# A change to a kernel

A Trainium2 kernel in Tile. Each change is traced through the code before it is run; then its result is given, and at the end why.

## The inputs

From the reference program:

~~~python
kernel_name = 'mk_flamingo_gated_d4_seqx_r8_0dbdb7'
~~~

The reference program's inputs, by name, type and shape:

~~~text
x: float32 [2, 256, 256]
ctx_2048: float32 [2, 512, 256]
mask_BxS2_bk0: bool [2, 512]
g_xattn: float32 [4]
g_ffn: float32 [4]
L0_ffn_W_up: float32 [1024, 256]
L0_ffn_W_gate: float32 [1024, 256]
L0_ffn_W_down: float32 [256, 1024]
L1_xattn_Wq: float32 [256, 2048]
L1_xattn_Wk: float32 [256, 2048]
L1_xattn_Wv: float32 [256, 2048]
L1_xattn_Wo: float32 [2048, 256]
L1_ffn_w_gate_up: float32 [2048, 256]
L1_ffn_w_down: float32 [256, 1024]
L2_xattn_Wq: float32 [256, 256]
L2_xattn_Wg: float32 [256, 256]
L2_xattn_bg: float32 [256]
L2_xattn_Wkv: float32 [512, 256]
L2_xattn_Wo: float32 [256, 256]
L2_ffn_router_w: float32 [256, 8]
L2_ffn_gate_w: float32 [8, 256, 512]
L2_ffn_up_w: float32 [8, 256, 512]
L2_ffn_down_w: float32 [8, 512, 256]
L3_ffn_router: float32 [256, 8]
L3_ffn_w_up_gate: float32 [8, 256, 352]
L3_ffn_w_down: float32 [8, 176, 256]
L3_ffn_shared_w_up_gate: float32 [256, 1408]
L3_ffn_shared_w_down: float32 [704, 256]
~~~

## The kernel

This version passes the check below. Parts that the changes do not touch are left out, as marked.

~~~python
from collections import deque
from contextlib import ExitStack
from functools import partial
import concourse.bass as bass
import concourse.tile as tile
from concourse import mybir
from concourse.masks import make_identity
from concourse._compat import with_exitstack
F32 = mybir.dt.float32
F32R = mybir.dt.float32r
I32 = mybir.dt.int32
U8 = mybir.dt.uint8
AF = mybir.ActivationFunctionType
ALU = mybir.AluOpType
AX = mybir.AxisListType
P = 128
NT = 4
D = 256
T = NT * P
B = 2
M = 512
E = 8
WCOLS = 2048
WBUFS = 8
SLOTS = 12
BLK = 32
Q4, Q2 = 11, 15
QUADS = 6
CAP = 160
J = 704
JCH = [(i * P, min(P, J - i * P)) for i in range(6)]
FCH = [(i * P, P) for i in range(8)]
ICH2 = [(i * P, P) for i in range(4)]
ICH3 = [(0, 88), (88, 88)]
@with_exitstack
def flamingo(ctx: ExitStack, tc: tile.TileContext, a: dict, out: bass.AP):
    nc = tc.nc
    def pool(name, bufs, space=None):
        kw = {} if space is None else {"space": space}
        return ctx.enter_context(tc.tile_pool(name=name, bufs=bufs, **kw))
    const = pool("const", 1)
    q4 = pool("q4", Q4)
    q2 = pool("q2", Q2)
    q1 = pool("q1", 4)
    small = pool("small", 6)
    ps_tr = pool("ps_tr", 2, bass.MemoryType.PSUM)
    ps_acc = pool("ps_acc", 2, bass.MemoryType.PSUM)
    x = const.tile([P, NT, D], F32, name="x")
    ctx_nat = const.tile([P, B, 2, 2 * D], F32, name="ctx_nat")
    ctxT = const.tile([P, 2, B * M], F32, name="ctxT")
    graw = const.tile([P, 8], F32, name="graw")
    def load_context(queue, tile, b):
        if tile is ctx_nat:
            queue.dma_start(ctx_nat[:, b], a["ctx"][b * M : (b + 1) * M, :].rearrange("(h p r) d -> p h (r d)", p=P, r=2))
        else:
            queue.dma_start(ctxT[:, :, b * M : (b + 1) * M],
                            a["ctxT"][:, b * M : (b + 1) * M].rearrange("(k p) m -> p k m", p=P))
    def load_x(queue, b):
        queue.dma_start(x[:, 2 * b : 2 * b + 2, :], a["x"][b * 256 : (b + 1) * 256, :].rearrange("(n p) d -> p n d", p=P))
    load_x(nc.sync, 0)
    load_context(nc.scalar, ctx_nat, 0)
    load_context(nc.sync, ctxT, 0)
    load_x(nc.scalar, 1)
    load_context(nc.sync, ctx_nat, 1)
    nc.scalar.dma_start(graw[:, 0:4], a["g_xattn"].partition_broadcast(P))
    nc.scalar.dma_start(graw[:, 4:8], a["g_ffn"].partition_broadcast(P))
    load_context(nc.sync, ctxT, 1)
    slab = const.tile([P, SLOTS, WCOLS], F32, name="slab")
    def load(i, name):
        rows, cols = a[name].shape
        nc.sync.dma_start(slab[0:rows, i, 0:cols], a[name])
        return slab[0:rows, i, 0:cols]
    def load_group(g):
        w = slab[:, 2 * g : 2 * g + 2, :].rearrange("p s c -> p (s c)")
        nc.sync.dma_start(w, a["l1_all"][g])
        return ([w[:, i * 1024 : (i + 1) * 1024].rearrange("p (k c) -> p k c", k=2) for i in range(3)]
                + [w[:, 3072:4096].rearrange("p (h d) -> p h d", d=D)])
    l0_w = [load(10, "l0_up"), load(11, "l0_gate"), load(4, "l0_down")]
    l1_w = [load_group(0), load_group(1)]
    mask_words = const.tile([P, B * M // 4], I32, name="mask_words")
    nc.sync.dma_start(mask_words, a["mask"].partition_broadcast(P))
    mask_u8 = mask_words.bitcast(U8)
    bg = const.tile([P, 2], F32, name="bg")
    nc.sync.dma_start(bg, a["bg"])
    router2 = const.tile([P, 2, E], F32, name="router2")
    nc.sync.dma_start(router2, a["router2"].rearrange("(k p) e -> p k e", p=P))
    router3 = const.tile([P, 2, E], F32, name="router3")
    nc.sync.dma_start(router3, a["router3"].rearrange("(k p) e -> p k e", p=P))
    woT2 = const.tile([P, 2, D], F32, name="woT2")
    nc.sync.dma_start(woT2, a["woT2"].rearrange("(k p) e -> p k e", p=P))
    ident = const.tile([P, P], F32, name="ident")
    make_identity(nc, ident)
    ones = const.tile([P, P], F32, name="ones")
    nc.gpsimd.memset(ones, 1.0)
    before = const.tile([P, P], F32, name="before")
    nc.gpsimd.affine_select(out=before, in_=ones, compare_op=ALU.is_gt, fill=0.0, base=0,
                            pattern=[[1, P]], channel_multiplier=-1)
    same_head = const.tile([P, 8, 16], F32, name="same_head")
    blk = [[-16, 8], [0, 16]]
    nc.gpsimd.affine_select(out=same_head, in_=ones.rearrange("p (h c) -> p h c", c=16), compare_op=ALU.is_ge,
                            fill=0.0, base=0, pattern=blk, channel_multiplier=1)
    nc.gpsimd.affine_select(out=same_head, in_=same_head, compare_op=ALU.is_ge, fill=0.0, base=15,
                            pattern=[[16, 8], [0, 16]], channel_multiplier=-1)
    same_flat = same_head.rearrange("p h c -> p (h c)")
    par = const.tile([P, 2], F32, name="par")
    for i in range(2):
        nc.vector.reduce_sum(par[:, i : i + 1], same_head[:, i::2, 0], axis=AX.X)
    eps_ln = const.tile([P, 1], F32, name="eps_ln")
    nc.gpsimd.memset(eps_ln, 1e-5)
    less_half = const.tile([P, 1], F32, name="less_half")
    nc.gpsimd.memset(less_half, -0.5)
    eps_z = const.tile([P, 1], F32, name="eps_z")
    nc.gpsimd.memset(eps_z, 1e-6)
    rev = const.tile([P, NT, E], F32, name="rev")
    for e in range(E):
        nc.gpsimd.memset(rev[:, :, e : e + 1], float(E - e))
    base3 = const.tile([P, NT, E], F32, name="base3")
    for e in range(E):
        last_const = nc.gpsimd.memset(base3[:, :, e : e + 1], float(CAP * e))
    dram = pool("slots", 1, bass.MemoryType.DRAM)
    xg = dram.tile([E * CAP, D], F32, name="xg")
# ... lines 122 to 127 left out
    turn = [0]
    def evict(dst, src):
        turn[0] ^= 1
        if turn[0]:
# ... lines 132 to 135 left out
    def later(fn, lag=2):
        pending.append(fn)
        while len(pending) > lag:
            pending.popleft()()
    def flush():
        while pending:
            pending.popleft()()
    def norm_tile(n, xn, root=False):
        st = small.tile([P, 6], F32, tag="st", name="st", bufs=4)
        mv = small.tile([P, 2], F32, tag="mv", name="mv", bufs=4)
        rstd = small.tile([P, 1], F32, tag="rstd", name="rstd", bufs=4)
        nc.vector.bn_stats(st, x[:, n, :])
        nc.vector.bn_aggr(mv, st)
        if root:
            nc.scalar.activation(rstd, mv[:, 1:2], AF.Sqrt, bias=eps_ln)
            nc.vector.reciprocal(rstd, rstd)
        else:
            nc.gpsimd.tensor_tensor(rstd, mv[:, 1:2], eps_ln, ALU.add)
            nc.gpsimd.tensor_tensor(rstd, rstd, less_half, ALU.pow)
        nc.vector.tensor_scalar(xn[:, n, :], x[:, n, :], mv[:, 0:1], rstd, ALU.subtract, ALU.mult)
    def norm_tiles(take):
        xn = q4.tile([P, NT, D], F32, tag="q4", name="xn")
        for n in range(NT):
            norm_tile(n, xn)
            tr = ps_tr.tile([P, 2, P], F32, tag="tr", name="tr")
            for k in range(2):
                nc.tensor.transpose(tr[:, k, :], xn[:, n, k * P : (k + 1) * P], ident)
            take(n, tr)
        return xn
    def normed_T(keep=False):
        xT = q4.tile([P, 2, T], F32, tag="q4", name="xT")
        xn = norm_tiles(lambda n, tr: nc.scalar.copy(xT[:, :, n * P : (n + 1) * P], tr))
        return (xn, xT) if keep else xT
    def by_batch(chunks, split=2):
        for b in range(B):
            for ci in range(split):
                yield ci, chunks[ci], slice(b * 256, (b + 1) * 256)
        for ci in range(split, len(chunks)):
            yield ci, chunks[ci], slice(0, T)
    def mm(shape=None):
        return ps_mm.tile(shape or [P, 512], F32, tag="mm", name="mm")
    def chain(dst, pairs):
        for i, (lhsT, rhs) in enumerate(pairs):
            nc.tensor.matmul(dst, lhsT=lhsT, rhs=rhs, start=(i == 0), stop=(i == len(pairs) - 1))
    def add_to_x(n, acc, scalar, cols=slice(0, D)):
        return nc.vector.scalar_tensor_tensor(x[:, n, cols], acc, scalar, x[:, n, cols], ALU.mult, ALU.add)
    def behind(i, j, reason):
        tc.add_manual_dep(i.ins, j.ins.name, mybir.DependencyInfo(
            mybir.DependencyClass.NoSync, mybir.DependencyReason.DATA), reason=reason)
    def softmax_rows(scores, total):
        nmax = small.tile([P, 1], F32, tag="nmax", name="nmax")
        nc.vector.reduce_max(nmax, scores, axis=AX.X, negate=True)
        pr = q2.tile([P, M], F32, tag="q2", name="prob")
        nc.scalar.activation(pr, scores, AF.Exp, bias=nmax, accum_out=total)
        return pr
    def hidden(xT, chunks, act_w, lin_w, hT):
        ps = {}
        for ci, (off, sz), ts in by_batch(chunks):
            if ci not in ps:
                ps[ci] = mm(), mm()
            pa, pb = ps[ci]
            for w, p in ((act_w, pa), (lin_w, pb)):
                chain(p[:sz, ts], [(w(k, off, sz), xT[:, k, ts]) for k in range(2)])
            if ts.stop == T:
                s = q2.tile([P, T], F32, tag="q2", name="silu")
                nc.scalar.activation(s[:sz, :], pa[:sz, :], AF.Silu)
                nc.vector.tensor_mul(hT[ci // 2][:sz, ci % 2, :], s[:sz, :], pb[:sz, :])
    def down(hT, chunks, w, scalar):
        for n in range(NT):
            acc = ps_acc.tile([P, D], F32, tag="acc", name="acc")
            chain(acc, [(hT[ci // 2][:sz, ci % 2, n * P : (n + 1) * P], w(ci, sz)) for ci, (_, sz) in enumerate(chunks)])
            add_to_x(n, acc, scalar(n))
    def ternary_sum(w, last):
        part = small.tile([P, 1], F32, tag="tq", name="tq_part")
        i = nc.vector.tensor_reduce(part, w, AX.X, ALU.add, apply_absolute_value=True)
        for j in last[-1:]:
            behind(i, j, "the attention's evictions go first")
        return part
    def ternary_signs(w, part, last):
        tot = ps_tr.tile([P, D], F32, tag="tr", name="tot")
        i = nc.tensor.matmul(tot[:, 0:1], lhsT=ones, rhs=part, start=True, stop=True)
        behind(i, last[-1], "one turn of the array's tiling for both")
        last.append(i)
        sc = small.tile([P, 3], F32, tag="tq_sc", name="tq_sc", bufs=3)
        nc.vector.tensor_scalar(sc[:, 0:1], tot[:, 0:1], 1.0 / (1024 * D), 1e-8, ALU.mult, ALU.add)
        nc.vector.tensor_scalar_mul(sc[:, 1:2], sc[:, 0:1], 0.5)
        nc.vector.tensor_scalar_mul(sc[:, 2:3], sc[:, 0:1], -0.5)
        for i in range(2):
            wi = w[:, i * 1024 : (i + 1) * 1024]
            t = q4.tile([P, 1024], F32, tag="q4", name="tern")
            nc.gpsimd.tensor_scalar(t, wi, sc[:, 2:3], None, ALU.is_lt)
            signs.append(q4.tile([P, 1024], F32R, tag="q4", name="signs"))
            nc.vector.scalar_tensor_tensor(signs[-1], wi, sc[:, 1:2], t, ALU.is_gt, ALU.subtract)
        return sc[:, 0:1]
    signs = []
    def halves(hi, lo, v):
        top = q2.tile([P, T], F32, tag="q2", name="top")
        nc.vector.tensor_scalar(top.bitcast(I32), v.bitcast(I32), -4096, None, ALU.bitwise_and)
        nc.scalar.copy(hi, top)
        nc.gpsimd.tensor_sub(lo, v, top)
    all_r = const.tile([P, D], F32, name="all_r")
    all_t = const.tile([P, D], F32, name="all_t")
    nc.gpsimd.memset(all_r, 0.0)
    nc.gpsimd.memset(all_t, 0.0)
    xn = q4.tile([P, NT, D], F32, tag="q4", name="xn")
    qm = slab[:, 5, :].rearrange("p (n i d) -> p n i d", n=NT, i=2)
    for n in range(NT):
        norm_tile(n, xn, root=True)
        for i in range(2):
            nc.vector.tensor_scalar(qm[:, n, i, :], xn[:, n, :], par[:, i : i + 1], 0.25, ALU.mult, ALU.mult)
    nc.scalar.activation(tg, graw, AF.Tanh)
    vo = slab[:, 6:8, :].rearrange("p s (x h i c) -> p s x h i c", x=4, i=2, c=32)
    ctxT_rows = ctxT.rearrange("p k (b i r) -> p k b i r", b=B, r=2)
    for i in range(2):
        nc.vector.memset(vo[:, :, :, :, i, 16 - 16 * i : 32 - 16 * i], 1.0)
    for b in range(B):
        for c in range(4):
            rows = ctxT_rows[:, c % 2, b, :, c // 2].rearrange("p (h i c) -> p h i c", i=2, c=16)
            for i in range(2):
                j = nc.gpsimd.tensor_copy(vo[:, b, c, :, i, 16 * i : 16 * i + 16], rows[:, :, i, :])
                behind(j, last_const, "the constants do not wait for a load")
    swap = const.tile([P, P], F32, name="swap")
    id4, sw4 = (t.rearrange("p (j w c) -> p j w c", j=4, w=2) for t in (ident, swap))
    for w in range(2):
        nc.vector.tensor_copy(sw4[:, :, w, :], id4[:, :, 1 - w, :])
    scales = []
    l0_psum = ExitStack()
    banks = l0_psum.enter_context(tc.tile_pool(name="ps_l0", bufs=1, space=bass.MemoryType.PSUM)).tile([P, 4, 2, D], F32, name="banks")
    def l0_scores(b, hf, i, half):
        es = []
        for k in range(2):
            c = 2 * half + k
            for j in range(4):
# ... lines 269 to 281 stand in the diff
            c = 2 * half + k
            for j in range(4):
                last = nc.tensor.matmul(acc[32 * j : 32 * j + 32, :], lhsT=vo[:, b, c, 4 * hf + j, i, :],
                                        rhs=es[2 * k + j // 2][:, j % 2, :], start=(c == 0), stop=(c == 3))
                if k == 0 and j == 0:
                    behind(last, scored[-1], "scores and values in turn")
        valued.append(last)
        if half:
            for m, t in enumerate(mixed):
                ours = par[:, (i + m) % 2 : (i + m) % 2 + 1]
                if i == 0:
                    nc.vector.tensor_scalar_mul(t, acc, ours)
                else:
                    nc.vector.scalar_tensor_tensor(t, acc, ours, t, ALU.mult, ALU.add)
    def l0_finish(b, hf, mixed, part):
        n = 2 * b + hf
        num, den = mixed
        p = ps_tr.tile([P, D], F32, tag="tr", name="den")
        turn = nc.tensor.matmul(p, lhsT=swap, rhs=den, start=True, stop=True)
        behind(turn, valued[-1], "scores and values in turn")
        valued.append(turn)
        r = q1.tile([P, D], F32, tag="q1", name="r0")
        nc.vector.reciprocal(r, p)
        nc.gpsimd.tensor_add(all_t, all_t, den)
        nc.gpsimd.tensor_add(all_r, all_r, r)
        nc.vector.tensor_mul(num, num, r)
        ends.append(add_to_x(n, num, gx(0)))
        if part is not None:
            scales.append(ternary_signs(l0_w[n], part, valued))
    def quarter(n, mixed, part):
        for i in range(2):
            acc = ps_acc.tile([P, D], F32, tag="acc", name="acc")
            for half in range(2):
                b, hf = n // 2, n % 2
                es = l0_scores(b, hf, i, half)
                yield partial(l0_values, b, hf, i, half, es, acc, mixed)
    finish = None
    for n in range(NT):
        both = q2.tile([P, 2, D], F32, tag="q2", name="mixed")
        mixed = [both[:, m, :] for m in range(2)]
        part = ternary_sum(l0_w[n], ends) if n < 3 else None
        for step, values in enumerate(quarter(n, mixed, part)):
            flush()
            later(values)
            if step == 1 and finish:
                finish()
        finish = lambda n=n, mixed=mixed, part=part: l0_finish(n // 2, n % 2, mixed, part)
    flush()
    finish()
    l0_psum.close()
    ps_mm = pool("ps_mm", 4, bass.MemoryType.PSUM)
    HD = 128
    def l1_values_of(g):
        v = slab[:, 8 + 2 * (g % 2) : 10 + 2 * (g % 2), :].rearrange("p s (m c) -> p (s m) c", m=4)
        for mt in range(8):
            p = mm()
            chain(p, [(ctxT[:, k, mt * P : (mt + 1) * P], l1_w[g][2][:, k, :])
                      for k in range(2)])
            nc.scalar.copy(v[:, mt, :], p)
        return v
    def l1_keys_of(h):
        kT = q4.tile([P, B * M], F32, tag="q4", name="kT")
        for b in range(B):
            p = mm()
            chain(p, [(l1_w[h // 4][1][:, k, (h % 4) * HD : (h % 4 + 1) * HD], ctxT[:, k, b * M : (b + 1) * M])
                      for k in range(2)])
            nc.scalar.copy(kT[:, b * M : (b + 1) * M], p)
        return kT
    v_next = l1_values_of(0)
    def transposed(pr, dst, view=None):
        tr = ps_tr.tile([P, 4, P], F32, tag="tr", name="tr")
        for c in range(4):
            nc.tensor.transpose(tr[:, c, :], pr[:, c * P : (c + 1) * P] if view is None else view(pr, c), ident)
        evict(dst, tr)
    def dense_ffn(layer, act, lin, dn):
        xT = normed_T()
        aw = act.rearrange("p (k e) -> p k e", k=2)
        lw = lin.rearrange("p (k e) -> p k e", k=2)
        dw = dn.rearrange("p (c d) -> p c d", d=D)
        hT = [q4.tile([P, 2, T], F32, tag="q4", name="hT") for _ in range(4)]
        hidden(xT, FCH, lambda k, o, s: aw[:, k, o : o + s], lambda k, o, s: lw[:, k, o : o + s], hT)
        down(hT, FCH, lambda c, s: dw[:, c, :], lambda n: gf(layer))
    def ternary_ffn():
        xs = [q4.tile([P, 2, T], F32R, tag="q4", name="xs") for _ in range(2)]
        def split(n, tr):
            cols = slice(n * P, (n + 1) * P)
            top = q1.tile([P, 2, P], F32, tag="q1", name="topx")
            nc.vector.tensor_scalar(top.bitcast(I32), tr.bitcast(I32), -4096, None, ALU.bitwise_and)
            nc.scalar.copy(xs[0][:, :, cols], top)
            nc.vector.tensor_sub(xs[1][:, :, cols], tr, top)
        norm_tiles(split)
        s2 = small.tile([P, 1], F32, tag="s2", name="s2", bufs=1)
        nc.vector.tensor_mul(s2, scales[1], scales[2])
        nc.vector.tensor_mul(s2, s2, gf(0))
        outs = [ps_acc.tile([P, T], F32, tag="acc", name="outT") for _ in range(2)]
        def l0_down(c, h):
            w = signs[4 + c // 4].rearrange("p (c d) -> p c d", d=D)[:, c % 4, :]
            for dh in range(2):
                for i in range(2):
                    nc.tensor.matmul(outs[dh], lhsT=w[:, dh * P : (dh + 1) * P], rhs=h[:, i, :],
                                     start=(c == 0 and i == 0), stop=(c == 7 and i == 1))
        ps = {}
        for c, _, ts in by_batch(FCH):
            if c not in ps:
                ps[c] = mm(), mm()
            for w, p in zip((0, 2), ps[c]):
                chain(p[:, ts], [(signs[w + k][:, c * P : (c + 1) * P], h[:, k, ts]) for k in range(2) for h in xs])
            if ts.stop == T:
                s = q2.tile([P, T], F32, tag="q2", name="silu")
                nc.scalar.activation(s, ps[c][0], AF.Silu, scale=scales[0])
                nc.vector.tensor_mul(s, s, ps[c][1])
                h = q4.tile([P, 2, T], F32R, tag="q4", name="hT")
                halves(h[:, 0, :], h[:, 1, :], s)
                later(lambda c=c, h=h: l0_down(c, h), 1)
        flush()
        for dh in range(2):
            p = outs[dh]
            o = q2.tile([P, T], F32, tag="q2", name="o0")
            nc.scalar.copy(o, p)
            tr = ps_tr.tile([P, NT, P], F32, tag="tr", name="tr")
            for n in range(NT):
                nc.tensor.transpose(tr[:, n, :], o[:, n * P : (n + 1) * P], ident)
            cols = x[:, :, dh * P : (dh + 1) * P]
            nc.vector.scalar_tensor_tensor(cols, tr, s2, cols, ALU.mult, ALU.add)
    ternary_ffn()
    l1_w += [load_group(2), load_group(3)]
    keys = deque(l1_keys_of(h) for h in range(2))
    xT = normed_T()
    def l1_scores(b, qT, kT):
        cols = slice(b * 256, (b + 1) * 256)
        es = []
        for half in range(2):
# ... lines 414 to 417 left out
            e = q2.tile([P, 2, D], F32, tag="q2", name="e1")
            nc.scalar.activation(e, s, AF.Exp)
            es.append(e)
        t = q2.tile([P, 2, D], F32, tag="q2", name="t1")
        nc.vector.tensor_add(t, es[0], es[1])
        nc.vector.tensor_add(t[:, 0, :], t[:, 0, :], t[:, 1, :])
        return es, t
    def l1_attend(b, hl, v, es, t, oT):
        acc = ps_acc.tile([P, 2, D], F32, tag="acc", name="acc")
        chain(acc[:, 0, :], [(v[:, b * 4 + c, hl * HD : (hl + 1) * HD], es[c // 2][:, c % 2, :]) for c in range(4)])
        chain(acc[:, 1, :], [(ones, t[:, 0, :])])
        r = q1.tile([P, D], F32, tag="q1", name="r1")
        nc.vector.reciprocal(r, acc[:, 1, :])
# ... lines 431 to 433 left out
    def l1_out(g, oTs):
        wo = l1_w[g][3]
        for n in range(NT):
            acc = ps_acc.tile([P, D], F32, tag="acc", name="acc")
# ... lines 438 to 444 left out
    for g in range(4):
        v, oTs = v_next, []
        for hl in range(4):
            h = 4 * g + hl
            kT = keys.popleft()
            qT = q2.tile([P, T], F32, tag="q2", name="qT")
# ... lines 451 to 453 left out
            oT = q2.tile([P, T], F32, tag="q2", name="oT")
            oTs.append(oT)
            for b in range(B):
                es, t = l1_scores(b, qT, kT)
                later(lambda b=b, hl=hl, v=v, es=es, t=t, oT=oT: l1_attend(b, hl, v, es, t, oT), 1)
            if h < 14:
                keys.append(l1_keys_of(h + 2))
# ... lines 461 to 472 left out
    own = small.tile([P, QUADS], F32, tag="own", name="own", bufs=1)
    own_i = small.tile([P, QUADS], I32, tag="own_i", name="own_i", bufs=1)
    nc.gpsimd.iota(own_i, pattern=[[P, QUADS]], base=0, channel_multiplier=1)
    nc.vector.tensor_copy(own, own_i)
    upto = small.tile([P, E, E], F32, tag="upto", name="upto", bufs=1)
    nc.vector.tensor_tensor(upto, iota[:, 0:E].unsqueeze(1).to_broadcast([P, E, E]),
                            iota[:, 0:E].unsqueeze(2).to_broadcast([P, E, E]), ALU.is_le)
    near = small.tile([P, E], F32, tag="near", name="near", bufs=1)
    far = small.tile([P, E], F32, tag="far", name="far", bufs=1)
    nc.vector.tensor_copy(near, iota[:, 0:512:64])
    nc.vector.tensor_scalar(far, near, -1.0, 448.0, ALU.mult, ALU.add)
# ... lines 484 to 497 left out
    def feature_map(dst, z):
        t = q2.tile(list(z.shape), F32, tag="q2", name="fm")
        nc.vector.tensor_scalar_min(t, z, 0.0)
        nc.scalar.activation(t, t, AF.Exp)
        nc.vector.scalar_tensor_tensor(dst, z, 0.0, t, ALU.max, ALU.add)
    k2 = [q4.tile([P, 4, D], F32, tag="q4", name="k2") for _ in range(B)]
    v2 = [q4.tile([P, 3, 2, P + 1], F32, tag="q4", name="v2") for _ in range(3)]
# ... lines 505 to 511 left out
    kv = q2.tile([P, B, 2, P], F32, tag="q2", name="kv")
    ks = q2.tile([P, B, 2, P], F32, tag="q2", name="ks")
    for b in range(B):
        for dh in range(2):
            p = ps_acc.tile([P, D], F32, tag="acc", name="acc")
# ... lines 517 to 531 left out
    for b in range(B):
# ... lines 533 to 537 left out
        for dh in range(2):
# ... lines 539 to 544 left out
            nc.vector.reciprocal(z, z)
            nc.vector.tensor_mul(gate2[:, dh, cols], gate2[:, dh, cols], z)
        for n in range(2 * b, 2 * b + 2):
            acc = ps_acc.tile([P, D], F32, tag="acc", name="acc")
# ... lines 549 to 551 left out
    def router_logits(xT, router):
        p = ps_acc.tile([P, NT, E], F32, tag="acc", name="acc")
# ... lines 554 to 556 left out
    def ranks(hot, counts=None):
        if counts is not None:
            c = mm([P, NT, E])
            chain(c, [(ones, hot)])
            nc.vector.reduce_sum(counts, c.rearrange("p n e -> p e n"), axis=AX.X)
        p = ps_acc.tile([P, NT, E], F32, tag="acc", name="acc")
        nc.tensor.matmul(p, lhsT=before, rhs=hot, start=True, stop=False)
        for i in range(1, NT):
            nc.tensor.matmul(p[:, i:, :], lhsT=ones, rhs=hot[:, 0 : NT - i, :], start=False, stop=(i == NT - 1))
        return p
    def rtile(shape=(P, NT, E)):
        return small.tile(list(shape), F32, tag=f"r{len(shape)}", name="route", bufs=12)
# ... lines 569 to 582 left out
    nc.scalar.activation(prob, p, AF.Exp, scale=-1.0)
    nc.vector.tensor_scalar_add(prob, prob, 1.0)
    nc.vector.reciprocal(prob, prob)
    top, hot = first_max(prob)
    def etile(n=E):
        return small.tile([P, E] if n == E else [P, n], F32, tag=f"e{n}", name="experts", bufs=4 if n == E else 1)
# ... lines 589 to 596 left out
    nc.vector.tensor_tensor(cum, upto, nb.unsqueeze(1).to_broadcast([P, E, E]), ALU.mult)
# ... lines 598 to 600 left out
    nc.vector.scalar_tensor_tensor(nb, nb, float(BLK), far, ALU.mult, ALU.add)
    t, u = rtile(), rtile()
    nc.vector.tensor_scalar(t, place[:, 0:NT, :], 64.0, None, ALU.is_ge)
    nc.vector.tensor_tensor(t, t, nb.unsqueeze(1).to_broadcast([P, NT, E]), ALU.mult)
    nc.vector.tensor_tensor(u, place[:, 0:NT, :], near.unsqueeze(1).to_broadcast([P, NT, E]), ALU.add)
# ... lines 606 to 610 left out
    for n in range(NT):
        g = q4.tile([P, SL], F32, tag="q4", name="there")
        nc.vector.tensor_scalar(g, iota, slot[:, n : n + 1], None, ALU.is_equal)
        there.append(g)
# ... lines 615 to 619 left out
    owner_i = small.tile([P, E], I32, tag="owner_i", name="owner_i", bufs=1)
    nc.vector.tensor_scalar(owner_i, owner, float(E - 1), None, ALU.min)
    _, owners = nc.values_load_multi_w_load_instructions(
        owner_i[0:1, :], engines=[mybir.EngineType.SP], min_val=0, max_val=E - 1,
        skip_runtime_bounds_check_because="a count, cut at 7")
    diag = q2.tile([P, NT, P], F32, tag="q2", name="diag")
    nc.vector.tensor_tensor(diag, ident.unsqueeze(1).to_broadcast([P, NT, P]),
                            slot.unsqueeze(2).to_broadcast([P, NT, P]), ALU.mult)
    c2 = const.tile([P, NT], F32, name="c2")
    nc.vector.tensor_scalar_mul(c2, top, gf(2))
    xsT = [q4.tile([P, SL], F32, tag="q4", name="xsT") for _ in range(2)]
# ... lines 631 to 636 left out
    row = q2.tile([P, T], F32, tag="q2", name="row")
    p = mm()
    chain(p, [(ones, diag.rearrange("p n t -> p (n t)"))])
# ... lines 640 to 642 left out
    def l2_up(q):
        pa, pb = mm(), mm()
        for w, ps in ((0, pa), (1, pb)):
            for k in range(2):
                for j in range(4):
                    nc.tensor.matmul(ps[j * BLK : (j + 1) * BLK, :], lhsT=xsT[k][:, (4 * q + j) * BLK : (4 * q + j + 1) * BLK],
                                     rhs=gu2[:, home(q, j), w, k, :],
                                     start=(k == 0), stop=(k == 1))
        if q < 4:
            for i in (2 * q, 2 * q + 1):
                nc.sync.dma_start(slab[:, 4 + i, :], a["l2_gu_all"][bass.ds(owners[i], 1), :, :].rearrange("e p c -> (e p) c"))
        s = q2.tile([P, T], F32, tag="q2", name="silu")
        nc.scalar.activation(s, pa, AF.Silu)
        h = q2.tile([P, T], F32, tag="q2", name="h2")
        nc.vector.tensor_mul(h, s, pb)
        return h
    def l2_turn(h):
        hT = q2.tile([P, 4, P], F32, tag="q2", name="hT2")
        transposed(h, hT)
        return hT
    def l2_down(q, hT):
        acc = ps_tr.tile([P, D], F32, tag="tr", name="acc2")
# ... lines 665 to 669 left out
        if q < 4:
            for i in (2 * q, 2 * q + 1):
                nc.sync.dma_start(dn2[:, i, :, :].rearrange("p c d -> p (c d)"),
                                  a["l2_dn_all"][bass.ds(owners[i], 1), :, :].rearrange("e p c -> (e p) c"))
# ... lines 674 to 676 left out
    def l2_back(q, o, y):
        back = q2.tile([P, T], F32, tag="q2", name="back")
        nc.vector.tensor_scalar(back, row, own[:, q : q + 1], None, ALU.is_equal)
        for n in range(NT):
            i = nc.tensor.matmul(y[n // 2][:, n % 2, :], lhsT=back[:, n * P : (n + 1) * P], rhs=o,
                                 start=(q == 0 and n % 2 == 0), stop=(q == QUADS - 1 and n % 2 == 1))
            if n % 2:
                behind(i, first, "the bank's marks are cleared first")
            first = i
    y = [ps_acc.tile([P, 2, D], F32, tag="acc", name="y2") for _ in range(2)]
# ... lines 687 to 708 left out
    nc.vector.tensor_scalar(fill.rearrange("p b m -> p (b m)"), mask_u8, -1.0, 1e30, ALU.add, ALU.mult)
    gvalid = const.tile([P, B], F32, name="gvalid")
    nc.vector.reduce_max(gvalid, mask16, axis=AX.X)
    nc.vector.tensor_scalar(gvalid, gvalid, 16.0, gx(3), ALU.mult, ALU.mult)
    xT = normed_T()
    def l3_scores(n):
# ... lines 715 to 717 left out
        s = q2.tile([P, M], F32, tag="q2", name="s3")
        nc.vector.tensor_mul(s, p, mask16[:, b, :])
        nc.vector.tensor_add(s, s, fill[:, b, :])
        total = small.tile([P, 1], F32, tag="tot", name="tot")
        pr = softmax_rows(s, total)
        r = small.tile([P, 1], F32, tag="rtot", name="rtot")
        nc.vector.reciprocal(r, total)
        nc.vector.tensor_mul(r, r, gvalid[:, b : b + 1])
        return pr, r
    def l3_values(n, pr, r):
        b = n // 2
        pT = q2.tile([P, 4, P], F32, tag="q2", name="pT")
        transposed(pr, pT, lambda t, c: t.rearrange("p (h i r) -> p h i r", h=2, r=2)[:, c // 2, :, c % 2])
        acc = ps_acc.tile([P, D], F32, tag="acc", name="acc")
        chain(acc, [(pT[:, c, :], ctx_nat[:, b, c // 2, (c % 2) * D : (c % 2 + 1) * D]) for c in range(4)])
# ... lines 733 to 743 left out
    nc.vector.tensor_scalar(rest, hot1, -1.0, 1.0, ALU.mult, ALU.add)
    nc.vector.tensor_mul(rest, rest, lg)
    nc.vector.scalar_tensor_tensor(rest, hot1, -3.0e38, rest, ALU.mult, ALU.add)
# ... lines 747 to 751 left out
    nc.vector.scalar_tensor_tensor(near, place, float(CAP - 1), base3, ALU.min, ALU.add)
# ... lines 753 to 756 left out
    for k, hot in enumerate((hot1, hot2)):
# ... lines 758 to 764 left out
        nc.vector.scalar_tensor_tensor(g, kept[:, k, :], -4096.0, s, ALU.mult, ALU.add)
        nc.vector.tensor_scalar_add(goes[:, k, :], g, 4096.0)
    sent = []
    for n in range(NT):
        for k in range(2):
            i = nc.gpsimd.indirect_dma_start(
                out=xg, out_offset=bass.IndirectOffsetOnAxis(ap=goes[:, k, n : n + 1], axis=0),
                in_=xn[:, n, :], in_offset=None, bounds_check=E * CAP - 1, oob_is_err=False)
            for other in sent:
                tc.declare_no_dep(i.ins, other.ins, reason="disjoint rows")
            sent.append(i)
    hS = [q4.tile([P, 2, T], F32, tag="q4", name="hS") for _ in range(3)]
# ... lines 777 to 779 left out
    nc.scalar.activation(w2_, w2_, AF.Exp)
    nc.vector.tensor_scalar_add(w1, w2_, 1.0)
    nc.vector.reciprocal(w1, w1)
# ... lines 783 to 788 left out
    for g in range(5):
        t = q2.tile([P, 2, D], F32, tag="q2", name="xg_sb")
        back = nc.sync.dma_start(t, xg_rows[g])
        for i in sent:
            tc.add_manual_dep(back.ins, i.ins.name, mybir.DependencyInfo(mybir.DependencyClass.Sync, mybir.DependencyReason.DATA),
                              reason="rows of every scatter are read")
        tr = ps_tr.tile([P, 4, P], F32, tag="tr", name="tr")
        for k in range(2):
            for r in range(2):
                nc.tensor.transpose(tr[:, 2 * k + r, :], t[:, r, k * P : (k + 1) * P], ident)
        evict(xgT[:, :, g * 2 * P : (g + 1) * 2 * P], tr.rearrange("p (k r) s -> p k (r s)", k=2))
    def l3_hidden(e):
# ... lines 801 to 806 left out
        s = q2.tile([88, 2, CAP], F32, tag="q2", name="silu3")
        nc.scalar.activation(s, pa, AF.Silu)
        hT = q2.tile([88, 2, CAP], F32, tag="q2", name="hT3")
        nc.vector.tensor_mul(hT, s, pb)
        return hT
    def l3_down(e, hT):
        dw = dn3[e // 4].rearrange("p (e c d) -> p e c d", e=4, d=D)[:, e % 4]
        acc = ps_acc.tile([80, 2, D], F32, tag="acc", name="acc")
        for h in range(2):
            chain(acc[:, h, :], [(hT[:, c, h * 80 : h * 80 + 80], dw[:, c, :]) for c in range(2)])
        o = q2.tile([80, 2, D], F32, tag="q2", name="o3")
# ... lines 818 to 824 left out
    for n in range(NT):
        o = q2.tile([P, 2, D], F32, tag="q2", name="o3g")
        for k in range(2):
            nc.gpsimd.indirect_dma_start(
                out=o[:, k, :], out_offset=None, in_=og,
                in_offset=bass.IndirectOffsetOnAxis(ap=slots[:, k, n : n + 1], axis=0))
# ... lines 831 to 833 left out
    off = small.tile([P, 2], F32, tag="off", name="off", bufs=1)
    nc.vector.tensor_reduce(off[:, 0:1], all_t, AX.X, ALU.max)
    nc.vector.reciprocal(off[:, 0:1], off[:, 0:1])
# ... lines 837 to 841 left out
    good = ps_acc.tile([P, D], F32, tag="acc", name="good")
    nc.tensor.matmul(good[:, 0:1], lhsT=ones, rhs=off[:, 0:1], start=True, stop=True)
    bad = small.tile([P, 1], I32, tag="bad", name="bad", bufs=1)
    nc.vector.tensor_scalar(bad, good[:, 0:1], float(P), None, ALU.is_lt)
    return nc.values_load(bad[0:1, 0:1], min_val=0, max_val=1, skip_runtime_bounds_check_because="a comparison's result is 0 or 1")
@with_exitstack
def general(ctx: ExitStack, tc: tile.TileContext, a: dict, out: bass.AP):
    nc = tc.nc
    def pool(name, bufs, space=None):
        kw = {} if space is None else {"space": space}
        return ctx.enter_context(tc.tile_pool(name=name, bufs=bufs, **kw))
# ... lines 853 to 858 left out
    ps_mm = pool("ps_mm", 4, bass.MemoryType.PSUM)
    ps_tr = pool("ps_tr", 2, bass.MemoryType.PSUM)
    ps_acc = pool("ps_acc", 2, bass.MemoryType.PSUM)
    x = const.tile([P, NT, D], F32, name="x")
    nc.sync.dma_start(x, a["x"].rearrange("(n p) d -> p n d", p=P))
    ctx_nat = const.tile([P, B, 2, 2 * D], F32, name="ctx_nat")
    nc.sync.dma_start(
        ctx_nat.rearrange("p b h c -> p (b h) c"),
# ... lines 867 to 891 left out
    def load_more():
        while len(tiles) < len(order):
# ... lines 894 to 902 left out
            rows, cols = a[nm].shape
# ... lines 904 to 907 left out
            else:
                assert cols <= WCOLS
                w = wpool.tile([rows, cols], F32, tag="w", name=nm)
# ... lines 911 to 918 left out
    ones = const.tile([P, P], F32, name="ones")
    nc.gpsimd.memset(ones, 1.0)
    before = const.tile([P, P], F32, name="before")
    nc.gpsimd.affine_select(out=before, in_=ones, compare_op=ALU.is_gt, fill=0.0, base=0,
# ... lines 923 to 925 left out
    nc.gpsimd.affine_select(out=same_head, in_=ones.rearrange("p (h c) -> p h c", c=16), compare_op=ALU.is_ge,
# ... lines 927 to 945 left out
    turn = [0]
    def evict(dst, src):
        turn[0] ^= 1
        if turn[0]:
# ... lines 950 to 953 left out
    def later(fn, lag=2):
        pending.append(fn)
# ... lines 956 to 960 left out
    def layernorm():
        st = small.tile([P, NT, 6], F32, tag="st", name="st", bufs=2)
        mv = small.tile([P, NT, 2], F32, tag="mv", name="mv", bufs=2)
        rstd = small.tile([P, NT], F32, tag="rstd", name="rstd", bufs=2)
        xn = xnp.tile([P, NT, D], F32, tag="xn", name="xn", bufs=1)
# ... lines 966 to 969 left out
        nc.vector.reciprocal(rstd, rstd)
        for n in range(NT):
            nc.vector.tensor_scalar(xn[:, n, :], x[:, n, :], mv[:, n, 0:1], rstd[:, n : n + 1],
                                    ALU.subtract, ALU.mult)
        return xn
    def normed_T():
        xn = layernorm()
        xT = xnp.tile([P, 2, T], F32, tag="xT", name="xT")
        for k in range(2):
            tr = ps_tr.tile([P, NT, P], F32, tag="tr", name="tr")
            for n in range(NT):
                nc.tensor.transpose(tr[:, n, :], xn[:, n, k * P : (k + 1) * P], ident)
            evict(xT[:, k, :], tr.rearrange("p n t -> p (n t)"))
# ... lines 983 to 988 left out
    def add_to_x(n, acc, scalar, cols=slice(0, D)):
        nc.vector.scalar_tensor_tensor(x[:, n, cols], acc, scalar, x[:, n, cols], ALU.mult, ALU.add)
    def softmax_rows(scores, total):
        nmax = small.tile([P, 1], F32, tag="nmax", name="nmax")
        nc.vector.reduce_max(nmax, scores, axis=AX.X, negate=True)
        pr = work.tile([P, M], F32, tag="prob", name="prob", bufs=4)
        nc.scalar.activation(pr, scores, AF.Exp, bias=nmax, accum_out=total)
        return pr
    def hidden(xT, chunks, act_w, lin_w, hT):
        for ci, (off, sz) in enumerate(chunks):
# ... lines 999 to 1001 left out
            s = work.tile([P, T], F32, tag="silu", name="silu", bufs=3)
            nc.scalar.activation(s[:sz, :], pa[:sz, :], AF.Silu)
            nc.vector.tensor_mul(hT[:sz, ci, :], s[:sz, :], pb[:sz, :])
    def down(hT, chunks, w, scalar):
        for n in range(NT):
            acc = ps_acc.tile([P, D], F32, tag="acc", name="acc")
            chain(acc, [(hT[:sz, ci, n * P : (n + 1) * P], w(ci, sz)) for ci, (_, sz) in enumerate(chunks)])
# ... lines 1009 to 1014 left out
    def l0_scores(b, tt, h, sums):
        hf, j, i = h // 8, (h % 8) // 2, h % 2
        s = mm()
        nc.tensor.matmul(s, lhsT=qm[32 * j : 32 * j + 32, 2 * b + hf, i, tt * P : (tt + 1) * P],
                         rhs=ctx_nat[32 * j : 32 * j + 32, b, hf, :], start=True, stop=True)
        return softmax_rows(s, sums[:, h : h + 1])
    def transposed(pr, dst, view=None):
        tr = ps_tr.tile([P, 4, P], F32, tag="tr", name="tr")
        for c in range(4):
            nc.tensor.transpose(tr[:, c, :], pr[:, c * P : (c + 1) * P] if view is None else view(pr, c), ident)
        evict(dst, tr)
    def l0_values(b, tt, h, pr, acc):
        pT = work.tile([P, 4, P], F32, tag="pT", name="pT", bufs=2)
# ... lines 1028 to 1030 left out
    def l0_finish(b, tt, sums, acc):
        r = small.tile([P, 16], F32, tag="l0r", name="l0r", bufs=2)
        nc.vector.reciprocal(r, sums)
        aT = work.tile([P, 16, 16], F32, tag="aT", name="aT")
        nc.vector.tensor_tensor(aT, acc.rearrange("p (h c) -> p h c", c=16),
                                r.unsqueeze(2).to_broadcast([P, 16, 16]), ALU.mult)
        def back():
            for hf in range(2):
                tr = ps_tr.tile([P, 4, P], F32, tag="tr", name="tr")
                nc.tensor.transpose(tr[:, 0, :], aT.rearrange("p h c -> p (h c)")[:, hf * P : (hf + 1) * P], ident)
                add_to_x(2 * b + hf, tr[:, 0, :], gx(0), slice(tt * P, (tt + 1) * P))
        later(back)
    def ternary(w):
        part = small.tile([P, 1], F32, tag="tq", name="tq_part")
        nc.vector.tensor_reduce(part, w, AX.X, ALU.add, apply_absolute_value=True)
        tot = mm()
        nc.tensor.matmul(tot[:, 0:1], lhsT=ones, rhs=part, start=True, stop=True)
        sc = small.tile([P, 4], F32, tag="tq_sc", name="tq_sc", bufs=3)
        nc.vector.tensor_scalar(sc[:, 0:1], tot[:, 0:1], 1.0 / (1024 * D), 1e-8, ALU.mult, ALU.add)
        nc.vector.tensor_scalar_mul(sc[:, 1:2], sc[:, 0:1], 0.5)
        nc.vector.tensor_scalar_mul(sc[:, 2:3], sc[:, 0:1], -0.5)
        nc.vector.tensor_scalar_mul(sc[:, 3:4], sc[:, 0:1], -1.0)
        for i in range(2):
            wi = w[:, i * 1024 : (i + 1) * 1024]
            t = work.tile([P, 1024], F32, tag="tern", name="tern")
            nc.vector.tensor_scalar(t, wi, sc[:, 1:2], None, ALU.is_gt)
            nc.vector.scalar_tensor_tensor(t, wi, sc[:, 2:3], t, ALU.is_lt, ALU.subtract)
            nc.vector.scalar_tensor_tensor(t, t, sc[:, 3:4], wi, ALU.mult, ALU.subtract)
            nc.gpsimd.tensor_add(wi, wi, t)
    for b in range(B):
        for tt in range(2):
            sums = small.tile([P, 16], F32, tag="l0s", name="l0s", bufs=2)
            acc = ps_acc.tile([P, D], F32, tag="acc", name="acc")
            for h in range(16):
                pr = l0_scores(b, tt, h, sums)
                later(lambda b=b, tt=tt, h=h, pr=pr, acc=acc: l0_values(b, tt, h, pr, acc))
            later(lambda b=b, tt=tt, sums=sums, acc=acc: l0_finish(b, tt, sums, acc))
# ... lines 1068 to 1100 left out
    def l1_scores(b, qt, qT, kT):
# ... lines 1102 to 1104 left out
        total = small.tile([P, 1], F32, tag="tot", name="tot")
        pr = softmax_rows(s, total)
        r = small.tile([P, 1], F32, tag="rtot", name="rtot")
        nc.vector.reciprocal(r, total)
        nc.gpsimd.tensor_scalar_mul(pr, pr, r)
        return pr
    def l1_attend(b, hl, v, pT, oT):
        acc = ps_acc.tile([P, D], F32, tag="acc", name="acc")
        chain(acc, [(v[:, b * 4 + c, hl * HD : (hl + 1) * HD], pT[:, c, :]) for c in range(4)])
        evict(oT[:, b * 256 : (b + 1) * 256], acc)
    def l1_out(g, oTs):
        wo = tiles[f"l1_wo{g // 2}"].rearrange("p (h d) -> p h d", d=D)
        for n in range(NT):
            acc = ps_acc.tile([P, D], F32, tag="acc", name="acc")
# ... lines 1119 to 1124 left out
    for g in range(4):
        v, oTs = v_next, []
        for hl in range(4):
# ... lines 1128 to 1133 left out
            oT = work.tile([P, T], F32, tag="oT", name="oT", bufs=6)
            oTs.append(oT)
            for b in range(B):
                pT = work.tile([P, 4, 256], F32, tag="pT2", name="pT2", bufs=2)
# ... lines 1138 to 1153 left out
    def feature_map(dst, z):
        t = work.tile([P, T], F32, tag="silu", name="fm", bufs=3)
        t = t[:, 0 : dst.shape[1]]
        nc.vector.tensor_scalar_min(t, z, 0.0)
        nc.scalar.activation(t, t, AF.Exp)
        nc.vector.scalar_tensor_tensor(dst, z, 0.0, t, ALU.max, ALU.add)
# ... lines 1160 to 1169 left out
    for b in range(B):
        for dh in range(2):
            p = ps_acc.tile([P, D], F32, tag="acc", name="acc")
# ... lines 1173 to 1179 left out
    q2 = work.tile([P, 2, T], F32, tag="kT", name="q2")
    gate2 = work.tile([P, 2, T], F32, tag="kT", name="gate2")
    for dh in range(2):
        p = mm()
        chain(p, [(wq2[:, k, dh * P : (dh + 1) * P], xT[:, k, :]) for k in range(2)])
        feature_map(q2[:, dh, :], p)
# ... lines 1186 to 1189 left out
    for b in range(B):
        cols = slice(b * 256, (b + 1) * 256)
        for dh in range(2):
            p = mm([P, 2, 256])
            chain(p[:, 0, :], [(kv[:, b, dh, :], q2[:, dh, cols])])
            chain(p[:, 1, :], [(ks[:, b, dh, :], q2[:, dh, cols])])
            z = work.tile([P, 256], F32, tag="z", name="z")
            nc.vector.tensor_scalar_add(z, p[:, 1, :], 1e-6)
            nc.vector.reciprocal(z, z)
            nc.vector.tensor_mul(z, z, p[:, 0, :])
            nc.vector.tensor_mul(gate2[:, dh, cols], gate2[:, dh, cols], z)
    for n in range(NT):
        acc = ps_acc.tile([P, D], F32, tag="acc", name="acc")
# ... lines 1203 to 1205 left out
    def router_logits(xT, router):
        p = ps_acc.tile([P, NT, E], F32, tag="acc", name="acc")
# ... lines 1208 to 1210 left out
    def rtile(shape=(P, NT, E)):
        return small.tile(list(shape), F32, tag=f"r{len(shape)}", name="route", bufs=12)
# ... lines 1213 to 1226 left out
    nc.scalar.activation(prob, p, AF.Exp, scale=-1.0)
    nc.vector.tensor_scalar_add(prob, prob, 1.0)
    nc.vector.reciprocal(prob, prob)
    top, hot = first_max(prob)
    c2 = const.tile([P, NT, E], F32, name="c2")
    nc.vector.tensor_tensor(c2, hot, wide(top), ALU.mult)
# ... lines 1233 to 1248 left out
    nc.vector.tensor_scalar(fill.rearrange("p b m -> p (b m)"), mask_u8, -1.0, 1e30, ALU.add, ALU.mult)
    gvalid = const.tile([P, B], F32, name="gvalid")
    nc.vector.reduce_max(gvalid, mask16, axis=AX.X)
    nc.vector.tensor_scalar(gvalid, gvalid, 16.0, gx(3), ALU.mult, ALU.mult)
    xT = normed_T()
    def l3_scores(n):
# ... lines 1255 to 1257 left out
        s = work.tile([P, M], F32, tag="silu", name="s3", bufs=3)
        nc.vector.tensor_mul(s, p, mask16[:, b, :])
        nc.vector.tensor_add(s, s, fill[:, b, :])
        total = small.tile([P, 1], F32, tag="tot", name="tot")
        pr = softmax_rows(s, total)
        r = small.tile([P, 1], F32, tag="rtot", name="rtot")
        nc.vector.reciprocal(r, total)
        nc.vector.tensor_mul(r, r, gvalid[:, b : b + 1])
        return pr, r
    def l3_values(n, pr, r):
        b = n // 2
        pT = work.tile([P, 4, P], F32, tag="pT", name="pT", bufs=2)
        transposed(pr, pT, lambda t, c: t.rearrange("p (h i r) -> p h i r", h=2, r=2)[:, c // 2, :, c % 2])
        acc = ps_acc.tile([P, D], F32, tag="acc", name="acc")
        chain(acc, [(pT[:, c, :], ctx_nat[:, b, c // 2, (c % 2) * D : (c % 2 + 1) * D]) for c in range(4)])
# ... lines 1273 to 1286 left out
    nc.vector.tensor_scalar(rest, hot1, -1.0, 1.0, ALU.mult, ALU.add)
    nc.vector.tensor_mul(rest, rest, lg)
    nc.vector.scalar_tensor_tensor(rest, hot1, -3.0e38, rest, ALU.mult, ALU.add)
# ... lines 1290 to 1292 left out
    nc.scalar.activation(w2_, w2_, AF.Exp)
    nc.vector.tensor_scalar_add(w1, w2_, 1.0)
    nc.vector.reciprocal(w1, w1)
# ... lines 1296 to 1298 left out
    place = ps_acc.tile([P, NT, E], F32, tag="acc", name="acc")
    for n in range(NT):
        chain(place[:, n, :], [(ones, sel[:, i, :]) for i in range(n)] + [(before, sel[:, n, :])])
    c3 = const.tile([P, NT, E], F32, name="c3")
    nc.vector.tensor_tensor(c3, hot1, wide(w1), ALU.mult)
    nc.vector.tensor_tensor(hot2, hot2, wide(w2_), ALU.mult)
    nc.vector.tensor_add(c3, c3, hot2)
    nc.vector.scalar_tensor_tensor(c3, place, float(CAP), c3, ALU.is_lt, ALU.mult)
# ... lines 1307 to 1381 left out
~~~

## The check

Each version is built for the chip and then run in the instruction-level simulator with its race detector on. The run must end, and the outputs must be finite and agree with the reference within bounds. A version can fail by a data race, a semaphore race, a deadlock, NaN or inf, wrong values, a read of memory that it has not written, or a refusal by the build. The simulator fills memory that was never written with NaN and refuses most reads of bytes that still belong to an earlier tile. Tile gives a tile its slot at its first write; tiles of one tag take their slots in the order in which the code first writes them, while other ready work may be reordered; a deadlock over slots is found when the kernel is built.

## Change 1, to the kernel above

~~~diff
--- before.py
+++ after.py
@@ -269,13 +269,17 @@
                 rows = slice(32 * j, 32 * j + 32)
                 last = nc.tensor.matmul(banks[:, j, k, :], lhsT=ctx_nat[rows, b, hf, c * P : (c + 1) * P],
                                         rhs=qm[rows, 2 * b + hf, i, :], start=True, stop=True)
+                for e in read[1 - k]:
+                    tc.declare_no_dep(last.ins, e.ins, reason="disjoint halves of banks")
                 if j == 0 and valued:
                     behind(last, valued[-1], "scores and values in turn")
+            read[k].clear()
             for j in range(0, 4, 2):
                 es.append(q2.tile([P, 2, D], F32, tag="q2", name="e0"))
-                nc.scalar.activation(es[-1], banks[:, j : j + 2, k, :], AF.Exp)
+                read[k].append(nc.scalar.activation(es[-1], banks[:, j : j + 2, k, :], AF.Exp))
         scored.append(last)
         return es
+    read = [[], []]
     scored, valued, ends, turned = [], [], [], []
     def l0_values(b, hf, i, half, es, acc, mixed):
         for k in range(2):
~~~

### Trace

1. The diff has one hunk, in `l0_scores` of `flamingo`.
- After each score matmul into `banks[:, j, k, :]`: `tc.declare_no_dep(last.ins, e.ins, ...)` for every `e` in `read[1 - k]`.
- `read[k].clear()` after the four matmuls of half `k`.
- The two `AF.Exp` activations reading `banks[:, j : j + 2, k, :]` are recorded in `read[k]`.
- New name `read = [[], []]`.
Touched: PSUM tile `banks`, pool `ps_l0`, TensorE writes and ScalarE reads. No shape, operand, tag or instruction changes.

2. Is `read` defined before use? It is assigned after the `def` and before the loop `for n in range(NT)` that calls `quarter` and so `l0_scores`. The closure only indexes it and calls `clear` and `append`. The values kept are instruction handles, used through `.ins` as in the existing `tc.declare_no_dep(i.ins, other.ins, reason="disjoint rows")`. The name resolves.

3. Layout of `banks`. The shape is `[P, 4, 2, D]` F32 with D = 256, so 4 × 2 × 256 × 4 = 8192 bytes per partition, 4 banks of 2048 bytes. With `ps_tr` 2 and `ps_acc` 2 that makes 8 banks. Element `[j, k]` starts at byte 2048·j + 1024·k. Index `j` picks the bank; index `k` picks the lower or upper 1024 bytes of that same bank. The output `banks[:, j, k, :]` spans all 128 partitions (lhsT has 128 columns), so all four quadrants.

4. First call, b=0, hf=0, i=0, half=0.
- k=0, c=0: `read[1]` is empty. Matmuls M0..M3 write bytes 0..1023 of banks 0..3. Activation A0 reads banks 0,1 lower halves; A1 reads banks 2,3 lower halves. `read[0] = [A0, A1]`.
- k=1, c=1: M4..M7 write bytes 1024..2047 of banks 0..3, each declared independent of A0 and A1. Then A2, A3 read upper halves; `read[1] = [A2, A3]`.

5. Does anything else order M4 against A0? M4 reads `ctx_nat[rows, ...]` and `qm[rows, 0, 0, :]`, the same tiles M0 needed, neither written by A0. `behind(last, valued[-1], ...)` is skipped because `valued` is empty on this call, and is a NoSync edge to a TensorE matmul in any case. The first consumer of A0's `es` tile is `l0_values`, deferred by `later(values)` until after this call returns. A0 waits only for M0 and M1. The Trainium skill's page "TensorE: Matmul & The Clock Gate" states that matmuls start and complete in program order, so M4 follows M3 directly, while A0 has just become ready. A TensorE write to bank 0 upper half and a ScalarE read of bank 0 lower half are left with no semaphore between them.

6. Are disjoint halves of one bank safe? The Trainium skill's page "PSUM — Partial Sum Buffer" says two engines on the same bank and quadrant collide even at disjoint columns, raising a collision error with wrong data for the reader, and that guarding must be by bank, not by address. The reason string "disjoint halves of banks" is true of bytes only. The pairs are M4, M5 against A0 (banks 0, 1) and M6, M7 against A1 (banks 2, 3). The removed edges were exactly the bank-level guards, and the missing order holds on every schedule.

7. Second call, half=1, c=2, k=0. `read[1] = [A2, A3]`; the new matmuls write lower halves and drop their edges to A2, A3. Same-byte reuse: the edges to A0, A1 are not declared away, since only `read[1 - k]` is walked. On this call `valued` is still empty (`flush()` runs after the generator yields), so nothing ties these matmuls to A2, A3: a second bank conflict.

8. Middle and last calls. From the third call the k=0 matmul sits behind `valued[-1]`, but that is the values of the call two back, which consumed older exponentials, not those in `read[1]`. For k=1, up to the sixteenth call (n=3, i=1, half=1, c=3), the pattern of step 4 repeats unchanged.

9. Accumulation bits. `start=True, stop=True` on the k=1 matmul clears the bits of the bank, not the data, so the lower half remains readable. No accumulation group spans `banks`; values in an ordered run stay right.

10. Remaining places. `e0` tiles from `q2` are allocated and first written in the same order as before. Removing edges adds no wait, so no cycle forms. No read of unwritten bytes appears: each activation still depends on the matmuls writing its half.

11. Weighing. One fault stands: unordered TensorE writes and ScalarE reads of the same PSUM bank, first M4 on bank 0 against A0 in the first `l0_scores` call. A pass would need the detector to compare bytes only and ignore banks; the check counts a bank conflict as a race. The forecast is a data race.

Verdict before the run: it fails with a data race (chance of passing: 8 in 100).

### Result

The version failed with a data race.

~~~text
PsumBankConflict: PSUM bank conflict (core 0): Activation READ(banks_218) and the earlier PE WRITE(banks_218) both use PSUM bank 4, partitions 0-31, and nothing orders them: the earlier instruction is PE instruction #5 and engine Activation is only synchronized with PE instructions through #4.
Prior Instruction I-231 :  PE Matmult out=[dt.float32@banks_218_set+256:[[2048, 128], [1, 256]]] in=[dt.float32@slab_88_set+10240:[[24576, 32], [1, 256]], dt.float32@ctx_nat_77_set+128:[[2048, 32], [1, 128]]] start_tensor_calc=True stop_tensor_calc=True tile_size=(32, 128) tile_position=(0, 0) 
Current Instruction I-228 : ACT Activation wait:S[PE_49]>=4 out=[dt.float32@e0_227_set:[[512, 128], [1, 512]]] in=[dt.float32@banks_218_set:[[2048, 128], [512, 2], [1, 256]], 0, 1, 0] func=ActivationFunctionType.Exp 
~~~

## Trying a fix

Step 6 found it: PE #5, M4 writing bytes 1024..2047 of PSUM bank 4, meets A0, which waits for only four matmuls. A half must own whole banks. Grouping by `j` pairs supplies that without putting different row tiles into one bank.

~~~diff
--- before.py
+++ after.py
@@ -264,18 +264,18 @@
     def l0_scores(b, hf, i, half):
         es = []
-        for k in range(2):
-            c = 2 * half + k
-            for j in range(4):
+        for u in range(2):
+            for k, j in ((0, 2 * u), (0, 2 * u + 1), (1, 2 * u), (1, 2 * u + 1)):
+                c = 2 * half + k
                 rows = slice(32 * j, 32 * j + 32)
                 last = nc.tensor.matmul(banks[:, j, k, :], lhsT=ctx_nat[rows, b, hf, c * P : (c + 1) * P],
                                         rhs=qm[rows, 2 * b + hf, i, :], start=True, stop=True)
-                for e in read[1 - k]:
+                for e in read[1 - u]:
                     tc.declare_no_dep(last.ins, e.ins, reason="disjoint halves of banks")
-                if j == 0 and valued:
+                if j % 2 == 0 and valued:
                     behind(last, valued[-1], "scores and values in turn")
-            read[k].clear()
-            for j in range(0, 4, 2):
+            read[u].clear()
+            for k in range(2):
                 es.append(q2.tile([P, 2, D], F32, tag="q2", name="e0"))
-                read[k].append(nc.scalar.activation(es[-1], banks[:, j : j + 2, k, :], AF.Exp))
+                read[u].append(nc.scalar.activation(es[-1], banks[:, 2 * u : 2 * u + 2, k, :], AF.Exp))
         scored.append(last)
         return es
@@ -287,5 +287,5 @@
             for j in range(4):
                 last = nc.tensor.matmul(acc[32 * j : 32 * j + 32, :], lhsT=vo[:, b, c, 4 * hf + j, i, :],
-                                        rhs=es[2 * k + j // 2][:, j % 2, :], start=(c == 0), stop=(c == 3))
+                                        rhs=es[k + 2 * (j // 2)][:, j % 2, :], start=(c == 0), stop=(c == 3))
                 if k == 0 and j == 0:
                     behind(last, scored[-1], "scores and values in turn")
~~~

Pair `u` now owns banks `2 * u` and `2 * u + 1`, so each dropped edge joins accesses without a common bank, while same-pair edges remain. Each bank still has one row tile. The exponentials now come in pair-major order, and `k + 2 * (j // 2)` finds them; four `e0` tiles per call remain. The new risks are the changed write order in `q2` and the extra NoSync edges at `j == 2`; neither appears to close a cycle. Chance of passing: 88 in 100.

The patched version passed the check.

The pass bears out the bank-level cause. The patch cures the fault: pairs occupy different banks, so matmuls of one pair need no wait on the other pair's exponentials. It gives up the overlap of a pair's `k` halves, which share banks. "A half must own whole banks" is too strong, since ordering also protects. The extra edges at `j == 2` were not tested alone, and the patched version was not run on a chip. No run shows whether the declarations still remove a wait in the patched order.

## Why change 1 failed

The Trainium skill's page "PSUM — Partial Sum Buffer" gives the rule: two engines that access one bank and quadrant at the same time collide even at disjoint columns. Before the change, the dependencies that `tc.declare_no_dep` removed ordered these accesses. That page measured status 1004 and wrong read data on trn2, so on a chip the exponentials could be computed from wrong data when the accesses overlap in time (not run).

The trace in hindsight. Steps 3 and 6 decided it, with the missing order that step 5 found.

Step 5, "A0 waits only for M0 and M1", is false: the message shows a wait for four PE instructions, likely M0 to M3. M4 stays uncovered.

Step 8, "that is the values of the call two back", is false for calls 7, 11 and 15: `finish()` has just run, so `valued[-1]` is the `tot` matmul of `ternary_signs`. It does not depend on `read[1]` either.

The result settles step 11's doubt: between two engines in PSUM the detector compares banks, not only bytes. The conflict of step 7 was not reported by a run.

To carry over. When a change declares accesses of one PSUM tile by two different engines independent, a read against a read included, convert both slices to 2 KiB banks and 32-partition quadrants. Disjoint columns inside one bank and quadrant still need ordering.
